# A change to a kernel

A Trainium2 kernel in raw Bass. Each change is traced through the code before it is run; then its result is given, and at the end why.

## The inputs

From the reference program:

~~~python
kernel_name = 'mk_sandwich_d1_jaxref_r4_8ac30d'
~~~

The reference program's inputs, by name, type and shape:

~~~text
L0_attn_x: float32 [4, 512, 512]
L0_attn_Wq: float32 [16, 32, 32]
L0_attn_Wdkv: float32 [16, 128, 32]
L0_attn_Wuk: float32 [16, 128, 32]
L0_attn_Wuv: float32 [16, 128, 32]
L0_attn_ln_g: float32 [16, 128]
L0_attn_ln_b: float32 [16, 128]
L0_attn_Wo_h: float32 [16, 32, 32]
L0_attn_Wo: float32 [512, 512]
L0_attn_bo: float32 [512]
L0_ffn_w_gate: int8 [512, 2048]
L0_ffn_w_up: int8 [512, 2048]
L0_ffn_w_down: int8 [2048, 512]
L0_ffn_s_gate: float32 [2048]
L0_ffn_s_up: float32 [2048]
L0_ffn_s_down: float32 [512]
~~~

## The kernel

This version passes the check below. Parts that the changes do not touch are left out, as marked.

~~~python
import math
from contextlib import ExitStack
import concourse.bass as bass
from concourse import mybir
P = 128
BATCH, SEQ, EMB = 4, 512, 512
HEADS, HD, LAT = 16, 32, 128
INTER = 2048
TOKENS = BATCH * SEQ
TILES = TOKENS // P
SEQ_TILES = SEQ // P
UNITS = BATCH * HEADS
GROUPS = EMB // P
GH = P // HD
ITILES = INTER // P
CHUNK = 512
CTILES = CHUNK // P
STACK = 3 * HD
EPS = 1e-5
QUADS = BATCH * GROUPS
ASLOTS = 11
X2_SCALE = 2048.0
KEY_BOUND = 256.0
VALUE_BOUND = 2048.0
LATENT_MAX = 11.5
FUSE_BOUND = 32000.0
RAW_BOUND = 2.0 ** 16
NEG = -1e30
EARLY = 2
SETUP_PE = ["mean", "wukT", "wuvT", "vecT", "bdqT", "bdoT", "A", "U", "G", "keybound", "valuebound", "M", "N",
            "keybias", "vb", "woT0", "woT1", "woT2", "woT3", "bo", "fuseT", "fuseall"]
SETUP_DVE = ["ones", "bdzero", "gmnzero", "Wc", "wukT", "vecT", "bdqT", "absA", "absU", "gA", "gU", "bounds",
             "M", "N", "bA", "bU", "keybias", "vb", "fusemax", "done", "fusered", "fusebound"]
SETUP_ACT = ["wuvT", "bdoT", "G", "woT0", "woT1", "woT2", "woT3", "bo"]
def nth(order, name):
    return order.index(name) + 1
class Step:
    def __init__(self, unit, loop, const):
        self.unit, self.loop, self.const = unit, loop, const
    def minus(self, lag):
        return Step(self.unit, self.loop, self.const - lag)
    def times(self, k, plus=0):
        whole = k * self.const + plus
        return whole if self.loop is None else self.loop * (k * self.unit) + whole
    @property
    def parity(self):
        return self.const % 2
    @property
    def slot(self):
        return self.const % 4
    @property
    def batch(self):
        q = self.const // self.unit
        return q if self.loop is None else self.loop + q
    @property
    def sub(self):
        return self.const % self.unit
def wait(eng, sem, value):
    if isinstance(value, int) and value <= 0:
        return
    eng.wait_ge(sem, value)
def wait_apart(eng, sem, value, tally):
    if isinstance(value, int) and value <= 0:
        return
    eng.wait_ge(sem, value)
    eng.sem_inc(tally, 1)
def pipelined(eng, n, unit, stages, peel=4):
    deepest = max(lag for lag, _ in stages)
    def step(s, base):
        for lag, fn in stages:
            at = s.minus(lag)
            if base is None or 0 <= base - lag < n:
                fn(at)
    for s in range(peel):
        step(Step(unit, None, s), s)
    with eng.Fori(peel // unit, n // unit) as loop:
        for u in range(unit):
            step(Step(unit, loop, u), None)
    for s in range(n, n + deepest):
        step(Step(unit, None, s), s)
def unrolled(n, stages):
    for s in range(n + max(lag for lag, _ in stages)):
        for lag, fn in stages:
            if 0 <= s - lag < n:
                fn(s - lag)
A_UNITS = [((a,), 3) for a in range(GH)] + [((a,), 2) for a in range(GH)] + [((0, 1), 1), ((2, 3), 1),
                                                                             ((0, 1, 2, 3), 0)]
A_COUNT = len(A_UNITS)
B_COUNT = 10
B_AT, C_AT, EVAC_AT = 17, ((0, 25), (1, 31), (3, 31), (2, 31)), 33
P_READY = {0: 4, 1: 8, 3: 8, 2: 10}
P_AT = {0: lambda a: (a, 0, 512), 1: lambda a: (4 + a, 0, 384), 3: lambda a: (4 + a, 384, 128),
        2: lambda a: (8 + a // 2, 256 * (a % 2), 256)}
LEAD = 9
MIX_AT = [99 + 11 * t for t in range(8)] + [185, 192, 199, 203, 207, 211, 215, 219]
FEED_AT = 194
DOWN_AT = FEED_AT + 2 * ITILES
SLOTS = DOWN_AT + 8
PAIRED = 9
def projection(slot, stages):
    step, at = divmod(slot + LEAD * ASLOTS, ASLOTS)
    for when, lag, fn in stages:
        if when == at and 0 <= step - lag < TILES:
            fn(step - lag)
def mixing(slot, stages):
    for at, fn in stages:
        for t in range(TILES):
            if slot == MIX_AT[t] + (at if t <= 8 else (at + 1) // 2):
                fn(t)
def feeding(slot, stages):
    for at, fn in stages:
        i, rest = divmod(slot - FEED_AT - at, 2)
        if rest == 0 and 0 <= i < ITILES:
            fn(i, i, i % 2)
def due(slot, at):
    n, rest = divmod(slot - at, ASLOTS)
    return n if rest == 0 and 0 <= n < QUADS else None
def block_kernel(nc, x, Wq, Wdkv, Wuk, Wuv, ln_g, ln_b, Wo_h, Wo, bo, w_gate, w_up, w_down,
                 s_gate, s_up, s_down, out):
    f32, f16, bf16 = mybir.dt.float32, mybir.dt.float16, mybir.dt.bfloat16
    ALU, ACT, AX = mybir.AluOpType, mybir.ActivationFunctionType, mybir.AxisListType
    ctx = ExitStack()
    with ctx:
        def sb(name, shape, dt):
            return ctx.enter_context(nc.sbuf_tensor(name, shape, dt))
        def sem(name):
            return ctx.enter_context(nc.semaphore(name))
# ... lines 128 to 142 left out
        NM = sb("NM", [P, 2, 2, GH * SEQ_TILES], f16)
        NMT = sb("NMT", [P, 2, HD], f16)
        Rc = sb("Rc", [P, SEQ // HD], f32)
        T1 = sb("T1", [P, SEQ], f32)
        RA = sb("RA", [P, SEQ], f32)
        GMN = sb("GMN", [P, GROUPS, 3, P], f32)
        WoT = sb("WoT", [P, GROUPS, EMB], f32)
        bo_all = sb("bo_all", [P, EMB], f32)
        sdown = sb("sdown", [P, EMB], f32)
        REG_W = sb("REG_W", [P, 3 * GROUPS * INTER], f16)
        V = sb("V", [P, TILES, HEADS, HD], f32)
        OT = sb("OT", [P, QUADS, SEQ], f32)
        STK = sb("STK", [P, 3, 2, GH, SEQ], f16)
        REG_P = sb("REG_P", [P, 2 * B_COUNT * 512], f32)
        SX = nc.dram_tensor("SX", (BATCH, P, 2 * GROUPS, SEQ), f16).ap()
        SK = nc.dram_tensor("SK", (QUADS, P, 2, SEQ), f16).ap()
        NMD = nc.dram_tensor("NMD", (2, P, HD), f16).ap()
        def flat(t):
            names = "abcd"[:len(t.shape) - 1]
            return t[(slice(None),) * len(t.shape)].rearrange(f"p {' '.join(names)} -> p ({' '.join(names)})") \
                if len(names) > 1 else t[:, :]
        def carve(t, start, shape, dt=f32):
            n = math.prod(shape)
            words = n if dt == f32 else n // 2
            f = flat(t)
            v = f[:, start:start + words] if t.dtype == f32 else f[:, 2 * start:2 * (start + words)].bitcast(f32)
            v = v if dt == f32 else v.bitcast(dt)
            names = "abcd"[:len(shape)]
            return v.rearrange(f"p ({' '.join(names)}) -> p {' '.join(names)}",
                               **{k: s for k, s in zip(names[1:], shape[1:])}) if len(shape) > 1 else v
# ... lines 173 to 200 left out
        w_gu = REG_W[:, 0:2 * GROUPS * INTER].rearrange("p (m k n) -> p m k n", m=2, k=GROUPS)
# ... lines 202 to 207 left out
        PS = ctx.enter_context(nc.psum_tensor("PS", [P, 8, 512], f32))
        def bank(n):
            return PS[:, n, :]
        def bank16(n):
            return PS[:, n, :].bitcast(f16)
        def diagonal(n, rows):
            return PS[rows, n, :].rearrange("p (g c) -> p g c", c=P)[:, :, rows]
        def by_head(ap):
            return ap.rearrange("p (h c) -> p h c", c=HD)
        def q_stack(n):
            return STK[:, n % 3, 0, :, :]
        def k_stack(n):
            return STK[:, n % 3, 1, :, :]
# ... lines 221 to 243 left out
        p_value_raw = sem("p_value_raw")
# ... lines 245 to 251 left out
        p_klo_ready = sem("p_klo_ready")
# ... lines 253 to 255 left out
        x_stored = [sem(f"x_stored{n}") for n in range(2)]
        k_stored = [sem(f"k_stored{n}") for n in range(2)]
# ... lines 258 to 273 left out
        o_scaled = sem("o_scaled")
        o_x_in = [sem(f"o_x_in{n}") for n in range(2)]
        o_proj_done = sem("o_proj_done")
        o_y_raw = sem("o_y_raw")
# ... lines 278 to 292 left out
        wgu_in = sem("wgu_in")
# ... lines 294 to 310 left out
        PRIMED = 2
        w_gate, w_up, w_down = (w.bitcast(mybir.dt.int8) for w in (w_gate, w_up, w_down))
        x_tiles = x.rearrange("b (s p) e -> p (b s) e", p=P)
        out_tiles = out.rearrange("b (s p) e -> p (b s) e", p=P)
        def gram_and_values(t):
            at = 4 if t < PAIRED else 6
            return PS[:, at:at + 2, :].rearrange("p n (h m c) -> p (n h) m c", h=2, m=2)
        def across(r):
            return r.unsqueeze(2).to_broadcast([P, HEADS, HD])
        def stored(eng, sems, n):
            eng.wait_ge(sems[n % 2], (n // 2 + 1) * 16)
        block = ctx.enter_context(nc.Block())
        @block.sync
        def _(sp):
# ... lines 325 to 338 left out
            def load_p_x(t):
                wait(sp, p_ln_ready, t - 3)
                sp.dma_start(p_x[:, t % 4, :], x_tiles[:, t, :]).then_inc(p_x_in[t % 4], 16)
            def next_p_x(t):
                if t >= 4:
                    load_p_x(t)
            def store_x(t):
                b, s = divmod(t, SEQ_TILES)
                sp.wait_ge(p_xlo_ready, t + 1)
                sp.dma_start(SX[b, :, :, P * s:P * s + P], p_xs[:, t % 2, :, :, :].rearrange("p g h c -> p (g h) c"))\
                    .then_inc(x_stored[t % 2], 16)
            def store_k(n):
                sp.wait_ge(p_klo_ready, n + 1)
                sp.dma_start(SK[n], p_ks[:, n % 2, :, :]).then_inc(k_stored[n % 2], 16)
            def load_stack(n):
                for parity in range(2):
                    sp.wait_ge(x_stored[parity], 32 * (n // GROUPS + 1))
                stored(sp, k_stored, n)
                wait(sp, b_done, B_COUNT * (n - 2))
                b, g = divmod(n, GROUPS)
                for stack, parts in ((0, (0, 1, 0)), (1, (0, 0, 1))):
                    for i, part in enumerate(parts):
                        src = SX[b, :, 2 * g + part, :] if stack == 0 else SK[n, :, part, :]
                        sp.dma_start(STK[HD * i:HD * i + HD, n % 3, stack, :, :],
                                     src.rearrange("(a d) t -> d a t", d=HD)).then_inc(stack_in[n % 3], 16)
            def negmax_out(n):
                sp.wait_ge(nm_ready, n + 1)
                if n >= 2:
                    sp.wait_ge(nm_in[(n - 2) % 3], 16 * ((n - 2) // 3 + 1))
                sp.dma_start(NMD[n % 2], NMT[:, n % 2, :]).then_inc(nm_out[n % 2], 16)
            def negmax_in(n):
                stored(sp, nm_out, n)
                wait(sp, b_done, B_COUNT * (n - 2))
                sp.dma_start(q_stack(n)[STACK:STACK + 2, :, :].rearrange("p a (s j i) -> p (a s) j i", s=SEQ_TILES, i=HD),
                             NMD[n % 2].rearrange("(j p r) i -> p r j i", j=4, p=2)).then_inc(nm_in[n % 3], 16)
            for t in range(4):
                load_p_x(t)
            def load_o_x(t):
                if t == 0:
                    sp.wait_ge(p_ln_ready, TILES)
                wait(sp, o_x1_raw, t - 1)
                sp.dma_start(o_x[:, t % 2, :], x_tiles[:, t, :]).then_inc(o_x_in[t % 2], 16)
# ... lines 381 to 384 left out
            sp.sem_inc(chunk_stored, 1)
            with sp.Fori(0, BATCH) as c:
                for u in range(CTILES):
                    sp.wait_ge(out_ready, c * CTILES + (u + 2))
# ... lines 389 to 391 left out
                sp.sem_inc(chunk_stored, 1)
            sp.wait_ge(out_stored, 16 * TILES)
        @block.gpsimd
        def _(pool):
# ... lines 396 to 398 left out
            for m in (ident, ident16, identb):
                pool.affine_select(out=m[:, :], in_=m[:, :], compare_op=ALU.not_equal, fill=1.0, base=0,
                                   pattern=[[-1, P]], channel_multiplier=1).then_inc(consts_ready, 1)
            pool.affine_select(out=maskb[:, :], in_=maskb[:, :], compare_op=ALU.is_ge, fill=NEG, base=0,
                               pattern=[[-1, P]], channel_multiplier=1).then_inc(consts_ready, 1)
            pool.wait_ge(consts_ready, 9)
# ... lines 405 to 408 left out
            def x_scale(t):
                st = small[:, t % 4, :]
                pool.wait_ge(p_stats, t + 1)
                pool.tensor_tensor(st[:, 9:10], st[:, 8:9], halfneg[:, :], ALU.pow).then_inc(p_rstd, 1)
            def x_low(t):
                pool.wait_ge(p_xhi_ready, t + 1)
                pool.tensor_tensor(p_xs[:, t % 2, :, 1, :], p_xT[:, t % 2, :, :], p_xs[:, t % 2, :, 0, :],
                                   ALU.subtract).then_inc(p_xlo_ready, 1)
            def inverse(t):
                pool.wait_ge(p_var_eps, t + 1)
                pool.tensor_tensor(p_nw[:, t % 4, 1, :], p_nw[:, t % 4, 0, :], halfneg[:, :].to_broadcast([P, HEADS]),
                                   ALU.pow).then_inc(p_inverse, 1)
            def scaled_x(t):
                pool.wait_ge(p_inverse, t + 1)
                pool.tensor_tensor(by_head(p_ln[:, t % 4, :]), by_head(p_ln[:, t % 4, :]), across(p_nw[:, t % 4, 1, :]),
                                   ALU.mult).then_inc(p_scaled, 1)
            def value(t):
                pool.wait_ge(p_value_raw, t + 1)
                pool.tensor_tensor(V[:, t, :, :], V[:, t, :, :], across(p_nw[:, t % 4, 1, :]), ALU.mult)\
                    .then_inc(p_value_ready, 1)
            def causal(n, k):
                pool.wait_ge(b_exp, B_COUNT * n + k + 1)
                p = prob[:, n % 2, k, :]
                if k < 4:
                    p, blocks = p[:, 0:P], [[1, P]]
                elif k < 8:
                    p, blocks = p.rearrange("p (i c) -> p i c", c=P)[:, 0:4:3, :], [[0, 2], [1, P]]
                else:
                    p, blocks = p.rearrange("p (i c) -> p i c", c=P)[:, 0:4:2, :], [[0, 2], [1, P]]
                pool.affine_select(out=p, in_=p, compare_op=ALU.is_ge, fill=0.0, base=0, pattern=blocks,
                                   channel_multiplier=-1).then_inc(b_ready, 1)
            def scaled(n):
                pool.wait_ge(o_copied, n + 1)
                pool.wait_ge(s_spread, n + 1)
                pool.tensor_tensor(OT[:, n, :], OT[:, n, :], RA[:, :], ALU.mult).then_inc(o_scaled, 1)
            def load_gate_up():
                for parity in range(2):
                    pool.wait_ge(k_stored[parity], 16 * QUADS // 2)
                    pool.wait_ge(x_stored[parity], 16 * TILES // 2)
                for m, w in enumerate((w_gate, w_up)):
                    pool.dma_start(w_gu[:, m, :, :], w.rearrange("(k p) n -> p k n", p=P)).then_inc(wgu_in, 16)
            def load_down():
                pool.wait_ge(c_done, QUADS)
                pool.wait_ge(b_done, B_COUNT * QUADS)
                for h in range(2):
                    pool.dma_start(w_dn[h], w_down.rearrange("(h i p) n -> h p i n", h=2, p=P)[h]).then_inc(wdn_in, 16)
            def y_scale(t):
                st = small[:, t % 4, 16:]
                pool.wait_ge(o_y_stats, t + 1)
                pool.tensor_tensor(st[:, 9:10], st[:, 8:9], halfneg[:, :], ALU.pow).then_inc(o_y_rstd, 1)
            def x1_scale(t):
                st = small[:, t % 4, 32:]
                pool.wait_ge(o_x1_stats, t + 1)
                pool.tensor_tensor(st[:, 9:10], st[:, 8:9], halfneg[:, :], ALU.pow).then_inc(o_x1_rstd, 1)
            def x2_low(t):
                pool.wait_ge(o_hi_ready, t + 1)
                pool.tensor_tensor(o_parts[:, t % 2, 1, :], o_x2[:, t % 2, :], o_parts[:, t % 2, 0, :],
                                   ALU.subtract).then_inc(o_lo_ready, 1)
            def fused_low(n, i, u):
                pool.wait_ge(fhi_ready, n + (1 + PRIMED))
                pool.tensor_tensor(fused[:, 1, bass.ds(i, 1), :].rearrange("p a t -> p (a t)"), f_prod[:, u, :],
                                   fused[:, 0, bass.ds(i, 1), :].rearrange("p a t -> p (a t)"),
                                   ALU.subtract).then_inc(flo_ready, 1)
            pool.sem_inc(flo_ready, PRIMED)
            for slot in range(-LEAD * ASLOTS, SLOTS):
                n, k = divmod(slot - B_AT - 1, ASLOTS)
                if 0 <= n < QUADS and k < B_COUNT:
                    causal(n, k)
                projection(slot, [(1, 3, value), (3, 0, x_scale), (4, 2, x_low), (7, 2, inverse), (8, 2, scaled_x)])
                n = due(slot, EVAC_AT + 3)
                if n is not None:
                    scaled(n)
                mixing(slot, [(5, y_scale), (9, x1_scale), (12, x2_low)])
                feeding(slot, [(4, fused_low)])
                if slot == 14 * ASLOTS:
                    load_gate_up()
                if slot == FEED_AT + 10:
                    load_down()
            def finish(c):
                for u in range(CTILES):
                    t = c * CTILES + u
                    st = small[:, u % 2, 64:]
                    wait_apart(pool, y_stats, t + 1, tally)
                    pool.tensor_scalar(st[:, 8:9], st[:, 7:8], EPS, None, ALU.add).then_inc(y_pool, 1)
                    pool.wait_ge(y_pool, t * 2 + 1)
                    pool.wait_ge(y_ln, t + 1)
                    pool.tensor_tensor(st[:, 9:10], st[:, 8:9], halfneg[:, :], ALU.pow).then_inc(y_pool, 1)
                    wait_apart(pool, y_pool, t * 2 + 2, tally)
                    pool.tensor_scalar(st[:, 10:11], st[:, 6:7], st[:, 9:10], -1.0, ALU.mult, ALU.mult)\
                        .then_inc(y_rstd, 1)
            finish(0)
            with pool.Fori(1, BATCH) as c:
                with pool.Fori(0, ITILES // 2) as j:
                    for u in range(2):
                        fused_low(c * ITILES + (j * 2 + u), j * 2 + u, u)
                finish(c)
        @block.scalar
        def _(act):
# ... lines 507 to 516 left out
            for k in range(GROUPS):
                act.wait_ge(setup_pe, nth(SETUP_PE, f"woT{k}"))
                act.activation(WoT[:, k, :], bank(6 + k % 2), ACT.Copy, scale=kscale[:, 3:4]).then_inc(setup_act, 1)
            def ln(t):
                st = small[:, t % 4, :]
                act.wait_ge(p_shift, t + 1)
                wait(act, p_sT_done, t - 3)
                act.activation(p_ln[:, t % 4, :], p_x[:, t % 4, :], ACT.Identity,
                               scale=st[:, 9:10], bias=st[:, 10:11]).then_inc(p_ln_ready, 1)
            def xT(t):
                act.wait_ge(p_T_done, t + 1)
                wait(act, p_GN_done, t - 1)
                wait(act, p_xlo_ready, t - 1)
                act.activation(p_xT[:, t % 2, :, :].rearrange("p g c -> p (g c)"), bank(6), ACT.Copy)\
                    .then_inc(p_xT_ready, 1)
            def x_high(t):
                act.wait_ge(p_xT_ready, t + 1)
                if t >= 2:
                    stored(act, x_stored, t - 2)
                act.activation(p_xs[:, t % 2, :, 0, :], p_xT[:, t % 2, :, :], ACT.Copy).then_inc(p_xhi_ready, 1)
            def value_raw(t):
                act.wait_ge(p_prod_ready, t + 1)
                act.activation(V[:, t, :, :].rearrange("p (g a) d -> p g (a d)", g=GROUPS), gram_and_values(t)[:, :, 1, :],
                               ACT.Copy).then_inc(p_value_raw, 1)
            def scaled_xT(t):
                b, s = divmod(t, SEQ_TILES)
                act.wait_ge(p_sT_done, t + 1)
                wait(act, p_K_done, GROUPS * (b - 1))
                act.activation(p_xsT[:, b % 2, :, P * s:P * s + P], bank(7).rearrange("p (g c) -> p g c", c=P),
                               ACT.Copy).then_inc(p_xsT_ready, 1)
            def key_high(n):
                act.wait_ge(p_K_done, n + 1)
                if n >= 2:
                    stored(act, k_stored, n - 2)
                act.activation(p_ks[:, n % 2, 0, :], bank(6), ACT.Identity,
                               bias=keybiasT[:, n % GROUPS:n % GROUPS + 1]).then_inc(p_khi_ready, 1)
            def bo_total(t):
                if t == 0:
                    act.wait_ge(setup_pe, nth(SETUP_PE, "bo"))
                    act.activation(bo_all[:, :], bank(0), ACT.Copy).then_inc(setup_act, 1)
            def exps(n, k):
                v = B_COUNT * n + k
                act.wait_ge(b_done, v + 1)
                wait(act, c_done, n - 1)
                act.activation(prob[:, n % 2, k, :], bank(2 + v % 2), ACT.Exp, scale=kscale[:, 2:3])\
                    .then_inc(b_exp, 1)
            def copied(n):
                act.wait_ge(c_done, n + 1)
                act.activation(OT[:, n, :], bank(4), ACT.Copy).then_inc(o_copied, 1)
            def y_norm(t):
                st = small[:, t % 4, 16:]
                act.wait_ge(o_y_shift, t + 1)
                act.activation(o_y[:, t % 2, :], o_y[:, t % 2, :], ACT.Identity,
                               scale=st[:, 9:10], bias=st[:, 10:11]).then_inc(o_y_ln, 1)
            def x2_high(t):
                act.wait_ge(o_x2_ready, t + 1)
                wait(act, o_x2T_done, t - 1)
                act.activation(o_parts[:, t % 2, 0, :], o_x2[:, t % 2, :], ACT.Copy).then_inc(o_hi_ready, 1)
            def x2_T(t):
                b, s = divmod(t, SEQ_TILES)
                act.wait_ge(o_x2T_done, t + 1)
                act.activation(x2T[:, GROUPS * b:GROUPS * b + GROUPS, s, :, :],
                               bank16(7).rearrange("p (h k c) -> p k h c", h=2, c=P), ACT.Copy).then_inc(o_x2T_ready, 1)
            def silu(n, i, u):
                act.wait_ge(gate_done, n + 1)
                act.wait_ge(fuse_ready, n + 1)
                act.activation(f_silu[:, u, :], bank(u), ACT.Silu, scale=sgate[:, bass.ds(i, 1)]).then_inc(silu_ready, 1)
            def fused_high(n, i, u):
                act.wait_ge(fuse_ready, n + (1 + PRIMED))
                act.activation(fused[:, 0, bass.ds(i, 1), :].rearrange("p a t -> p (a t)"),
                               f_prod[:, u, :], ACT.Copy).then_inc(fhi_ready, 1)
# ... lines 588 to 590 left out
            for slot in range(-LEAD * ASLOTS, SLOTS):
# ... lines 592 to 600 left out
                if slot == FEED_AT + 3:
                    act.wait_ge(c_done, QUADS)
                feeding(slot, [(1, silu), (3, fused_high)])
            def finish(c):
                for u in range(CTILES):
                    st = small[:, u % 2, 64:]
                    act.wait_ge(y_rstd, c * CTILES + (u + 1))
                    act.activation(f_y[:, u % 2, :], f_y[:, u % 2, :], ACT.Identity,
                                   scale=st[:, 9:10], bias=st[:, 10:11]).then_inc(y_ln, 1)
# ... lines 610 to 619 left out
        def _(dve):
            links = [0]
            def link(ins):
                links[0] += 1
                ins.then_inc(setup_chain, 1)
                dve.wait_ge(setup_chain, links[0])
            def absolute(out, a):
                return dve.scalar_tensor_tensor(out, a, -1.0, a, ALU.mult, ALU.max)
            def x_stats(t):
                st = small[:, t % 4, :]
                dve.wait_ge(p_x_in[t % 4], (t // 4 + 1) * 16)
                wait(dve, p_ln_ready, t - 3)
                dve.bn_stats(st[:, 0:6], p_x[:, t % 4, :]).then_inc(p_stats_chain, 1)
            def x_aggregate(t):
                st = small[:, t % 4, :]
                dve.wait_ge(p_stats_chain, 2 * t + 1)
                dve.bn_aggr(st[:, 6:8], st[:, 0:6]).then_inc(p_stats_chain, 1)
            def x_var_eps(t):
                st = small[:, t % 4, :]
                dve.wait_ge(p_stats_chain, 2 * t + 2)
                dve.tensor_scalar(st[:, 8:9], st[:, 7:8], EPS, None, ALU.add).then_inc(p_stats, 1)
            def x_shift(t):
                st = small[:, t % 4, :]
                dve.wait_ge(p_rstd, t + 1)
                dve.tensor_scalar(st[:, 10:11], st[:, 6:7], st[:, 9:10], -1.0, ALU.mult, ALU.mult)\
                    .then_inc(p_shift, 1)
            def later(stage):
                return lambda t: None if t < EARLY else stage(t)
# ... lines 648 to 698 left out
            link(absolute(scratch[:, 0:16], scratch[:, 0:16]))
            dve.tensor_reduce(scratch[:, 16:17], scratch[:, 0:16], AX.X, ALU.max).then_inc(setup_dve, 1)
            dve.sem_inc(setup_dve, 1)
            def product(t):
                dve.wait_ge(p_GN_done, t + 1)
                wait(dve, p_var_ready, t)
                dve.tensor_tensor(p_prod.rearrange("p (g c) -> p g c", c=P), gram_and_values(t)[:, :, 0, :],
                                  p_ln[:, t % 4, :].rearrange("p (g c) -> p g c", c=P), ALU.mult)\
                    .then_inc(p_prod_ready, 1)
            def variance(t):
                dve.wait_ge(p_prod_ready, t + 1)
                wait(dve, p_inverse, t - 3)
                dve.tensor_reduce(p_nw[:, t % 4, 0, :], by_head(p_prod), AX.X, ALU.add).then_inc(p_var_ready, 1)
            def var_eps(t):
                dve.wait_ge(p_var_ready, t + 1)
                a = p_nw[:, t % 4, 0, :]
                dve.tensor_scalar(a, a, 0.0, EPS, ALU.max, ALU.add).then_inc(p_var_eps, 1)
            def key_low(n):
                dve.wait_ge(p_khi_ready, n + 1)
                dve.scalar_tensor_tensor(p_ks[:, n % 2, 1, :], bank(6), keybiasT[:, n % GROUPS:n % GROUPS + 1],
                                         p_ks[:, n % 2, 0, :], ALU.add, ALU.subtract).then_inc(p_klo_ready, 1)
            def fuse_limits(t):
                if t == 0:
                    dve.wait_ge(setup_pe, nth(SETUP_PE, "fuseT"))
                    dve.tensor_reduce(scratch[0:1, 17:18], bank(1)[0:1, 0:P], AX.X, ALU.max).then_inc(setup_dve, 1)
                if t == 1:
                    dve.wait_ge(setup_pe, nth(SETUP_PE, "fuseall"))
                    dve.tensor_scalar(scratch[:, 18:19], bank(2)[:, 0:1], 1e-30, RAW_BOUND ** 2 / FUSE_BOUND,
                                      ALU.max, ALU.mult).then_inc(setup_dve, 1)
                if t == 2:
                    dve.wait_ge(setup_dve, nth(SETUP_DVE, "fusebound"))
# ... lines 730 to 734 left out
            def maxima(n, j):
                u = A_COUNT * n + j
                heads, s = A_UNITS[j]
                w = (s + 1) * P
                dve.wait_ge(a_done, u + 1)
                if j == 0:
                    wait(dve, nm_chain, 2 * n - 2)
                dve.tensor_reduce(rowmax[:, n % 2, heads[0]:heads[-1] + 1, s],
                                  PS[:, u % 2, 0:len(heads) * w].rearrange("p (i c) -> p i c", c=w),
                                  AX.X, ALU.max).then_inc(a_read, 1)
            def negmax(n):
                top = rowmax[:, n % 2, :, :].rearrange("p a s -> p (a s)")
                dve.wait_ge(a_read, A_COUNT * (n + 1))
                wait(dve, nm_ready, n - 1)
                dve.tensor_scalar(NM[:, n % 2, 0, :], top, -1.0, None, ALU.mult).then_inc(nm_chain, 1)
                dve.wait_ge(nm_chain, 2 * n + 1)
                dve.scalar_tensor_tensor(NM[:, n % 2, 1, :], top, -1.0, NM[:, n % 2, 0, :],
# ... lines 752 to 757 left out
            def sums_T(n):
                dve.wait_ge(c_done, n + 1)
                wait(dve, s_inverse, n)
                dve.transpose(T1[:, :], bank(5)).then_inc(s_T, 1)
            def sums_inverse(n):
                dve.wait_ge(s_T, n + 1)
                wait(dve, s_spread, n)
                dve.reciprocal(Rc[:, :], T1[:, :].rearrange("p (j c) -> p j c", c=HD)[:, :, 0]).then_inc(s_inverse, 1)
            def sums_spread(n):
                dve.wait_ge(s_inverse, n + 1)
                wait(dve, o_scaled, n)
                dve.transpose(RA[:, :].rearrange("p (j c) -> p j c", c=HD),
                              Rc[:, :].unsqueeze(2).to_broadcast([P, SEQ // HD, HD])).then_inc(s_spread, 1)
            def y(t):
                if t == 0:
                    dve.wait_ge(p_ln_ready, TILES)
                dve.wait_ge(o_proj_done, t + 1)
                wait(dve, o_x1_raw, t - 1)
                dve.tensor_tensor(o_y[:, t % 2, :], bank(6), bo_all[:, :], ALU.add)\
                    .then_inc(o_y_raw, 1)
            def y_bn(t):
                dve.wait_ge(o_y_raw, t + 1)
                dve.bn_stats(small[:, t % 4, 16:22], o_y[:, t % 2, :]).then_inc(o_y_chain, 1)
            def y_aggregate(t):
                dve.wait_ge(o_y_chain, 2 * t + 1)
                dve.bn_aggr(small[:, t % 4, 22:24], small[:, t % 4, 16:22]).then_inc(o_y_chain, 1)
            def y_var_eps(t):
                dve.wait_ge(o_y_chain, 2 * t + 2)
                dve.tensor_scalar(small[:, t % 4, 24:25], small[:, t % 4, 23:24], EPS, None, ALU.add)\
                    .then_inc(o_y_stats, 1)
            def y_mean_shift(t):
                st = small[:, t % 4, 16:]
                dve.wait_ge(o_y_rstd, t + 1)
                dve.tensor_scalar(st[:, 10:11], st[:, 6:7], st[:, 9:10], -1.0, ALU.mult, ALU.mult)\
                    .then_inc(o_y_shift, 1)
            def x1_sum(t):
                dve.wait_ge(o_x_in[t % 2], (t // 2 + 1) * 16)
                dve.wait_ge(o_y_ln, t + 1)
                dve.tensor_tensor(x1[:, t, :], o_y[:, t % 2, :], o_x[:, t % 2, :], ALU.add).then_inc(o_x1_raw, 1)
            def x1_bn(t):
                dve.wait_ge(o_x1_raw, t + 1)
                dve.bn_stats(small[:, t % 4, 32:38], x1[:, t, :]).then_inc(o_x1_chain, 1)
            def x1_aggregate(t):
                dve.wait_ge(o_x1_chain, 2 * t + 1)
                dve.bn_aggr(small[:, t % 4, 38:40], small[:, t % 4, 32:38]).then_inc(o_x1_chain, 1)
            def x1_var_eps(t):
                dve.wait_ge(o_x1_chain, 2 * t + 2)
                dve.tensor_scalar(small[:, t % 4, 40:41], small[:, t % 4, 39:40], EPS, X2_SCALE ** -2,
                                  ALU.add, ALU.mult).then_inc(o_x1_stats, 1)
            def x1_mean_shift(t):
                st = small[:, t % 4, 32:]
                dve.wait_ge(o_x1_rstd, t + 1)
                dve.tensor_scalar(st[:, 10:11], st[:, 6:7], st[:, 9:10], -1.0, ALU.mult, ALU.mult)\
                    .then_inc(o_x1_shift, 1)
            def x2(t):
                st = small[:, t % 4, 32:]
                dve.wait_ge(o_x1_shift, t + 1)
                wait(dve, o_lo_ready, t - 1)
                if t == 0:
                    dve.wait_ge(p_sT_done, TILES)
                dve.tensor_scalar(o_x2[:, t % 2, :], x1[:, t, :], st[:, 9:10],
                                  st[:, 10:11], ALU.mult, ALU.add).then_inc(o_x2_ready, 1)
            def fuse(n, i, u):
                dve.wait_ge(up_done, n + 1)
                dve.wait_ge(silu_ready, n + (1 + PRIMED))
                dve.wait_ge(flo_ready, n + 1)
                dve.scalar_tensor_tensor(f_prod[:, u, :], bank(2 + u), sup[:, bass.ds(i, 1)], f_silu[:, u, :],
                                         ALU.mult, ALU.mult).then_inc(fuse_ready, 1)
# ... lines 826 to 844 left out
            def finish(c):
                def add_residual(u):
                    t = c * CTILES + u
                    dve.wait_ge(y_ln, t + (1 + PRIMED))
                    dve.tensor_tensor(f_out[:, u, :], f_y[:, u % 2, :],
                                      x1[:, bass.ds(t, 1), :].rearrange("p a e -> p (a e)"), ALU.add)\
                        .then_inc(out_ready, 1)
                dve.wait_ge(chunk_stored, c + 1)
                for u in range(CTILES):
                    t = c * CTILES + u
                    st = small[:, u % 2, 64:]
                    dve.wait_ge(out_ready, c * CTILES + (max(u - 1, 0) + 1))
                    dve.wait_ge(down_done, t + 2)
                    dve.tensor_tensor(f_y[:, u % 2, :], bank(4 + u % 2), sdown[:, :], ALU.mult)\
                        .then_inc(y_read, 1)
                    dve.wait_ge(y_read, t + (1 + PRIMED))
                    dve.bn_stats(st[:, 0:6], f_y[:, u % 2, :]).then_inc(y_chain, 1)
                    wait_apart(dve, y_chain, t + 1, tally)
                    dve.bn_aggr(st[:, 6:8], st[:, 0:6]).then_inc(y_stats, 1)
                    if u:
                        add_residual(u - 1)
                add_residual(CTILES - 1)
# ... lines 867 to 873 left out
        def _(pe):
            def transposes(n, src):
                for g in range(GROUPS):
                    last = pe.transpose(PS[:, n, P * g:P * g + P], src(g), ident[:, :])
                last.then_inc(setup_pe, 1)
            def products(n, lhs, rhs):
                for g in range(GROUPS):
                    last = pe.matmul(PS[:, n, P * g:P * g + P], lhs(g), rhs(g), start=True, stop=True)
                last.then_inc(setup_pe, 1)
            def tile_of(m):
                return lambda g: m[:, P * g:P * g + P]
            def group_of(m):
                return lambda g: m[:, g, :]
# ... lines 887 to 922 left out
            def xln_T(t):
                pe.wait_ge(p_ln_ready, t + 1)
                wait(pe, p_xT_ready, t)
                wait(pe, p_klo_ready, t - 5)
                if t > PAIRED:
                    pe.wait_ge(p_value_raw, t)
                for g in range(GROUPS):
                    last = pe.transpose(PS[:, 6, P * g:P * g + P], p_ln[:, t % 4, P * g:P * g + P], ident[:, :])
                last.then_inc(p_T_done, 1)
            def gram_values(t):
                pe.wait_ge(p_xT_ready, t + 1)
                wait(pe, p_value_raw, t)
                if t >= PAIRED:
                    pe.wait_ge(p_xsT_ready, t - 1)
                out = gram_and_values(t).rearrange("p g m c -> p g (m c)")
                for g in range(GROUPS):
                    last = pe.matmul(out[:, g, :], p_xT[:, t % 2, g, :], GMN[:, g, 0:3:2, :], start=True, stop=True)
                last.then_inc(p_GN_done, 1)
            def scaled_T(t):
                pe.wait_ge(p_scaled, t + 1)
                wait(pe, p_xsT_ready, t)
                if PAIRED <= t + 1 < TILES:
                    pe.wait_ge(p_value_raw, t + 2)
                for g in range(GROUPS):
                    last = pe.transpose(PS[:, 7, P * g:P * g + P], p_ln[:, t % 4, P * g:P * g + P], ident[:, :])
                last.then_inc(p_sT_done, 1)
            def keys(n):
                b, g = divmod(n, GROUPS)
                pe.wait_ge(p_xsT_ready, SEQ_TILES * (b + 1))
                pe.wait_ge(p_xT_ready, min(n + 6, TILES))
                wait(pe, p_klo_ready, n)
                wait(pe, o_y_raw, n - 10)
                if PAIRED <= n + 5 < TILES:
                    pe.wait_ge(p_value_raw, n + 6)
                pe.matmul(bank(6), GMN[:, g, 1, :], p_xsT[:, b % 2, g, :], start=True, stop=True).then_inc(p_K_done, 1)
            def leftovers(t):
                if t == 0:
                    pe.wait_ge(rows_in, 32)
                    pe.matmul(bank(0), ones[0:1, :], bo_all[0:1, :], start=True, stop=False)
                    for g in range(GROUPS):
                        last = pe.matmul(bank(0), vb_sb[:, g, :], WoT[:, g, :], start=False, stop=(g == GROUPS - 1))
                    last.then_inc(setup_pe, 1)
                    pe.transpose(bank(1)[0:1, 0:P], scratch[:, 16:17], ident[:, :]).then_inc(setup_pe, 1)
                if t == 1:
                    pe.wait_ge(setup_dve, nth(SETUP_DVE, "fusered"))
                    pe.matmul(bank(2)[:, 0:1], ones[0:1, :], scratch[0:1, 17:18], start=True, stop=True)\
                        .then_inc(setup_pe, 1)
            pe.wait_ge(setup_dve, nth(SETUP_DVE, "done"))
            pe.wait_ge(setup_act, nth(SETUP_ACT, "woT3"))
            def scores(n, j):
# ... lines 973 to 980 left out
                wait(pe, a_read, u - 1)
                for i, a in enumerate(heads):
                    pe.matmul(PS[:, u % 2, w * i:w * i + w], q_stack(n)[0:STACK, a, P * s:P * s + P],
                              k_stack(n)[0:STACK, a, 0:w], start=(i == 0), stop=False)
# ... lines 985 to 987 left out
            def shifted(n, k):
# ... lines 989 to 998 left out
                elif k < 8:
                    a = k - 4
                    pe.matmul(ps[:, 0:384], key[rows, a, P:2 * P], q[rows, a, P:SEQ], start=True, stop=False)
                    last = pe.matmul(ps[:, 384:512], key[rows, a, 3 * P:SEQ], q[rows, a, 3 * P:SEQ],
                                     start=False, stop=True)
                else:
                    for i in range(2):
                        a = 2 * (k - 8) + i
# ... lines 1007 to 1009 left out
            def weighted(n, t):
                b, g = divmod(n, GROUPS)
                pe.wait_ge(b_ready, B_COUNT * n + P_READY[t])
                if t == 0:
                    pe.wait_ge(p_value_ready, SEQ_TILES * (b + 1))
                    pe.wait_ge(p_value_raw, PAIRED)
                    wait(pe, o_copied, n)
                    wait(pe, s_T, n)
                for part in range(2):
                    for a in range(GH):
                        k, at, w = P_AT[t](a)
                        stationary = V[:, SEQ_TILES * b + t, GH * g + a, :] if part == 0 else ones[:, 0:HD]
                        last = pe.matmul(PS[HD * a:HD * a + HD, 4 + part, SEQ - w:SEQ], stationary,
                                         prob[:, n % 2, k, at:at + w], start=(t == 0), stop=(t == 2))
                if t == C_AT[-1][0]:
                    last.then_inc(c_done, 1)
            def project(t):
                b, s = divmod(t, SEQ_TILES)
                pe.wait_ge(o_scaled, GROUPS * (b + 1))
                wait(pe, o_y_raw, t)
                pe.wait_ge(p_klo_ready, min(t + 11, QUADS))
                pe.wait_ge(p_value_raw, TILES)
                for g in range(GROUPS):
                    last = pe.matmul(bank(6), OT[:, GROUPS * b + g, P * s:P * s + P], WoT[:, g, :],
                                     start=(g == 0), stop=(g == GROUPS - 1))
                last.then_inc(o_proj_done, 1)
            def x2_transposes(t):
                pe.wait_ge(o_lo_ready, t + 1)
                wait(pe, o_x2T_ready, t)
                pe.wait_ge(p_xsT_ready, TILES)
                for part in range(2):
                    for k in range(GROUPS):
                        at = P * (part * GROUPS + k)
                        last = pe.transpose(bank16(7)[:, at:at + P], o_parts[:, t % 2, part, P * k:P * k + P],
                                            ident16[:, :])
                last.then_inc(o_x2T_done, 1)
            def hidden(m, n, i, u, c):
                pe.wait_ge((silu_ready, fuse_ready)[m], n + 1)
                for k in range(GROUPS):
                    for part in range(2):
                        last = pe.matmul(bank(2 * m + u).rearrange("p (s t) -> p s t", t=P),
                                         w_gu[:, m, k, bass.ds(i * P, P)],
                                         x2T[:, bass.ds(c * GROUPS + k, 1), :, part, :].rearrange("p a s t -> p (a s) t"),
                                         start=(k == 0 and part == 0), stop=(k == GROUPS - 1 and part == 1))
                last.then_inc((gate_done, up_done)[m], 1)
            def gate(n, i, u):
                if n == 0:
                    pe.wait_ge(wgu_in, 32)
                    pe.wait_ge(o_x2T_ready, CTILES)
                    pe.wait_ge(a_read, A_COUNT * QUADS)
                    pe.wait_ge(b_exp, B_COUNT * QUADS)
                hidden(0, n, i, u, 0)
            def up(n, i, u):
                hidden(1, n, i, u, 0)
            def down(c, u):
                pe.wait_ge(y_read, c * CTILES + (u + 1))
                for i in range(ITILES):
                    if u == 0 and i in (0, ITILES - 2, ITILES - 1):
                        pe.wait_ge(flo_ready, c * ITILES + (max(i + 1, ITILES - 2) + PRIMED))
                    for part in range(2):
                        last = pe.matmul(bank(4 + u % 2), fused[:, part, i, P * u:P * u + P],
                                         w_dn[i // (ITILES // 2)][:, i % (ITILES // 2), :],
                                         start=(i == 0 and part == 0), stop=(i == ITILES - 1 and part == 1))
                last.then_inc(down_done, 1)
            pe.sem_inc(down_done, 1)
            for slot in range(-LEAD * ASLOTS, SLOTS):
                n, j = divmod(slot, ASLOTS)
                if 0 <= n < QUADS:
                    scores(n, j)
                projection(slot, [(1, 2, gram_values), (2, 3, leftovers), (5, 7, keys), (7, 3, scaled_T), (9, 1, xln_T)])
                n, k = divmod(slot - B_AT, ASLOTS)
                if 0 <= n < QUADS and k < B_COUNT:
                    shifted(n, k)
                for t, at in C_AT:
                    n = due(slot, at)
                    if n is not None:
                        weighted(n, t)
                mixing(slot, [(0, project), (14, x2_transposes)])
                feeding(slot, [(0, gate), (1, up)])
                u, rest = divmod(slot - DOWN_AT, 2)
                if rest == 0 and 0 <= u < CTILES:
                    if u == 0:
                        pe.wait_ge(wdn_in, 32)
                        pe.wait_ge(o_copied, QUADS)
                        pe.wait_ge(s_T, QUADS)
                    down(0, u)
            pe.wait_ge(o_x2T_ready, TILES)
            with pe.Fori(1, BATCH) as c:
                with pe.Fori(0, ITILES // 2) as j:
                    for u in range(2):
                        for m in range(2):
                            hidden(m, c * ITILES + (j * 2 + u), j * 2 + u, u, c)
                for u in range(CTILES):
                    down(c, u)
_INS = ["L0_attn_x", "L0_attn_Wq", "L0_attn_Wdkv", "L0_attn_Wuk", "L0_attn_Wuv", "L0_attn_ln_g", "L0_attn_ln_b",
        "L0_attn_Wo_h", "L0_attn_Wo", "L0_attn_bo", "L0_ffn_w_gate", "L0_ffn_w_up", "L0_ffn_w_down",
        "L0_ffn_s_gate", "L0_ffn_s_up", "L0_ffn_s_down"]
def kernel(**inputs):
    import numpy as np
    import concourse.bacc as bacc
    from concourse.bass_utils import run_bass_kernel_spmd
    nc = bacc.Bacc("TRN2", target_bir_lowering=False, num_devices=1)
    arrays, args = {}, []
    for name in _INS:
# ... lines 1114 to 1117 left out
        args.append(nc.dram_tensor(f"in_{name}", a.shape, mybir.dt.from_np(a.dtype), kind="ExternalInput").ap())
    args.append(nc.dram_tensor("out_x", (BATCH, SEQ, EMB), mybir.dt.float32, kind="ExternalOutput").ap())
    block_kernel(nc, *args)
    r = run_bass_kernel_spmd(nc, [arrays], core_ids=[0])
    return r.results[0]["out_x"]
~~~

## The check

Each version is built for the chip and then run in the instruction-level simulator with its race detector on. The run must end, and the outputs must be finite and agree with the reference within bounds. A version can fail by a data race, a semaphore race, a deadlock, NaN or inf, wrong values, a read of memory that it has not written, or a refusal by the build. The simulator fills memory that was never written with NaN and refuses most reads of bytes that still belong to an earlier tile. The race detector takes semaphore waits and drains, with what follows from them, as order. Queue order serves between TensorE's matmuls and transposes, except in the row-tile case below; on another engine it does not order a compute instruction's write after an earlier compute instruction's read, whatever the distance. It also counts as data races, when nothing orders them, two engines on one PSUM bank and 32-partition quadrant, reads included; two matmuls from different row tiles of one tiling mode into one bank and quadrant; and two Pool instructions in which different Q7 cores both read or both write the same 16 partitions, the cores being counted from each operand's start partition. A wait on an engine's compute instruction covers its earlier compute instructions. Most reads of SBUF or PSUM bytes last written under another tensor's name are refused, padding included.

## Change 1, to the kernel above

~~~diff
--- before.py
+++ after.py
@@ -34,27 +34,6 @@
 SETUP_ACT = ["wuvT", "bdoT", "G", "woT0", "woT1", "woT2", "woT3", "bo"]
 def nth(order, name):
     return order.index(name) + 1
-class Step:
-    def __init__(self, unit, loop, const):
-        self.unit, self.loop, self.const = unit, loop, const
-    def minus(self, lag):
-        return Step(self.unit, self.loop, self.const - lag)
-    def times(self, k, plus=0):
-        whole = k * self.const + plus
-        return whole if self.loop is None else self.loop * (k * self.unit) + whole
-    @property
-    def parity(self):
-        return self.const % 2
-    @property
-    def slot(self):
-        return self.const % 4
-    @property
-    def batch(self):
-        q = self.const // self.unit
-        return q if self.loop is None else self.loop + q
-    @property
-    def sub(self):
-        return self.const % self.unit
 def wait(eng, sem, value):
     if isinstance(value, int) and value <= 0:
         return
@@ -64,20 +43,6 @@
         return
     eng.wait_ge(sem, value)
     eng.sem_inc(tally, 1)
-def pipelined(eng, n, unit, stages, peel=4):
-    deepest = max(lag for lag, _ in stages)
-    def step(s, base):
-        for lag, fn in stages:
-            at = s.minus(lag)
-            if base is None or 0 <= base - lag < n:
-                fn(at)
-    for s in range(peel):
-        step(Step(unit, None, s), s)
-    with eng.Fori(peel // unit, n // unit) as loop:
-        for u in range(unit):
-            step(Step(unit, loop, u), None)
-    for s in range(n, n + deepest):
-        step(Step(unit, None, s), s)
 def unrolled(n, stages):
     for s in range(n + max(lag for lag, _ in stages)):
         for lag, fn in stages:
@@ -92,7 +57,8 @@
 P_AT = {0: lambda a: (a, 0, 512), 1: lambda a: (4 + a, 0, 384), 3: lambda a: (4 + a, 384, 128),
         2: lambda a: (8 + a // 2, 256 * (a % 2), 256)}
 LEAD = 9
-MIX_AT = [99 + 11 * t for t in range(8)] + [185, 192, 199, 203, 207, 211, 215, 219]
+MIX_AT = [99 + 11 * t for t in range(8)] + [184, 188, 193, 199, 205, 209, 213, 217]
+GATE_UP_AT = [154 + 4 * n for n in range(2 * GROUPS)]
 FEED_AT = 194
 DOWN_AT = FEED_AT + 2 * ITILES
 SLOTS = DOWN_AT + 8
@@ -105,7 +71,7 @@
 def mixing(slot, stages):
     for at, fn in stages:
         for t in range(TILES):
-            if slot == MIX_AT[t] + (at if t <= 8 else (at + 1) // 2):
+            if slot == MIX_AT[t] + (at if t < 8 else (at + 1) // 2):
                 fn(t)
 def feeding(slot, stages):
     for at, fn in stages:
@@ -441,12 +407,13 @@
                 pool.wait_ge(o_copied, n + 1)
                 pool.wait_ge(s_spread, n + 1)
                 pool.tensor_tensor(OT[:, n, :], OT[:, n, :], RA[:, :], ALU.mult).then_inc(o_scaled, 1)
-            def load_gate_up():
-                for parity in range(2):
-                    pool.wait_ge(k_stored[parity], 16 * QUADS // 2)
-                    pool.wait_ge(x_stored[parity], 16 * TILES // 2)
-                for m, w in enumerate((w_gate, w_up)):
-                    pool.dma_start(w_gu[:, m, :, :], w.rearrange("(k p) n -> p k n", p=P)).then_inc(wgu_in, 16)
+            def load_gate_up(n):
+                m, k = divmod(n, GROUPS)
+                if n == 0:
+                    for parity in range(2):
+                        pool.wait_ge(k_stored[parity], 16 * QUADS // 2)
+                        pool.wait_ge(x_stored[parity], 16 * TILES // 2)
+                pool.dma_start(w_gu[:, m, k, :], (w_gate, w_up)[m][P * k:P * k + P, :]).then_inc(wgu_in, 16)
             def load_down():
                 pool.wait_ge(c_done, QUADS)
                 pool.wait_ge(b_done, B_COUNT * QUADS)
@@ -480,8 +447,8 @@
                     scaled(n)
                 mixing(slot, [(5, y_scale), (9, x1_scale), (12, x2_low)])
                 feeding(slot, [(4, fused_low)])
-                if slot == 14 * ASLOTS:
-                    load_gate_up()
+                if slot in GATE_UP_AT:
+                    load_gate_up(GATE_UP_AT.index(slot))
                 if slot == FEED_AT + 10:
                     load_down()
             def finish(c):
@@ -1023,16 +990,17 @@
                                          prob[:, n % 2, k, at:at + w], start=(t == 0), stop=(t == 2))
                 if t == C_AT[-1][0]:
                     last.then_inc(c_done, 1)
-            def project(t):
+            def project(t, g):
                 b, s = divmod(t, SEQ_TILES)
-                pe.wait_ge(o_scaled, GROUPS * (b + 1))
-                wait(pe, o_y_raw, t)
-                pe.wait_ge(p_klo_ready, min(t + 11, QUADS))
-                pe.wait_ge(p_value_raw, TILES)
-                for g in range(GROUPS):
-                    last = pe.matmul(bank(6), OT[:, GROUPS * b + g, P * s:P * s + P], WoT[:, g, :],
-                                     start=(g == 0), stop=(g == GROUPS - 1))
-                last.then_inc(o_proj_done, 1)
+                if g == 0:
+                    pe.wait_ge(o_scaled, GROUPS * (b + 1))
+                    wait(pe, o_y_raw, t)
+                    pe.wait_ge(p_klo_ready, min(t + 11, QUADS))
+                    pe.wait_ge(p_value_raw, TILES)
+                last = pe.matmul(bank(6), OT[:, GROUPS * b + g, P * s:P * s + P], WoT[:, g, :],
+                                 start=(g == 0), stop=(g == GROUPS - 1))
+                if g == GROUPS - 1:
+                    last.then_inc(o_proj_done, 1)
             def x2_transposes(t):
                 pe.wait_ge(o_lo_ready, t + 1)
                 wait(pe, o_x2T_ready, t)
@@ -1054,7 +1022,7 @@
                 last.then_inc((gate_done, up_done)[m], 1)
             def gate(n, i, u):
                 if n == 0:
-                    pe.wait_ge(wgu_in, 32)
+                    pe.wait_ge(wgu_in, 32 * GROUPS)
                     pe.wait_ge(o_x2T_ready, CTILES)
                     pe.wait_ge(a_read, A_COUNT * QUADS)
                     pe.wait_ge(b_exp, B_COUNT * QUADS)
@@ -1084,7 +1052,7 @@
                     n = due(slot, at)
                     if n is not None:
                         weighted(n, t)
-                mixing(slot, [(0, project), (14, x2_transposes)])
+                mixing(slot, [(g, lambda t, g=g: project(t, g)) for g in range(GROUPS)] + [(14, x2_transposes)])
                 feeding(slot, [(0, gate), (1, up)])
                 u, rest = divmod(slot - DOWN_AT, 2)
                 if rest == 0 and 0 <= u < CTILES:
~~~

### Trace

1. Hunks in order.
 - `Step` and `pipelined` are deleted.
 - `MIX_AT[8:]` becomes 184, 188, 193, 199, 205, 209, 213, 217. `GATE_UP_AT` = 154, 158, ..., 182 is new.
 - `mixing` halves offsets for t = 8 too.
 - `load_gate_up(n)` becomes eight DMAs into `w_gu[:, m, k, :]`, semaphore `wgu_in`, with the storage waits only at n = 0. Its call site changes.
 - `project(t, g)` issues one matmul per call into bank 6. `gate` waits for `32 * GROUPS`. The PE `mixing` list gets g = 0..3 and then (14, `x2_transposes`).

2. Deleted names. No printed line calls `pipelined` or builds a `Step`. The engine loops use plain Python slots, and the later chunks use `Fori` variables with arithmetic. `unrolled` stays. Use in omitted lines cannot be checked.

3. Weight DMAs. n = 0 gives m = 0, k = 0 at slot 154, n = 3 gives (0,3) at 166, n = 4 gives (1,0) at 170, and n = 7 gives (1,3) at 182. The source `w[P*k:P*k+P, :]` is [128, 2048] and the destination is `w_gu[:, m, k, :]`, also [128, 2048]. This is the same mapping as "(k p) n -> p k n". The int8 to fp16 cast stays on the Pool queue, where the Trainium skill places casting DMAs.

4. Do DMAs 1 to 7 lack protection against the old `REG_W` contents? They follow DMA 0 in Pool's program, and Pool passed the `k_stored` and `x_stored` waits before issuing it. Each counter must reach 128 for all 8 stores of its parity, and nothing resets them. Later issue cannot reach bytes earlier than the old version did. The carve lines are left out, but the union of bytes and the waits are unchanged.

5. Count: 8 * 16 = 128 = `32 * GROUPS`. Only the full total is waited for, so shared increments in flight do not matter: 128 needs every completion. `gate(0)` at slot 194 follows the last issue at 182, and Pool's issue needs nothing from gate. `load_down` at 204 uses its own semaphore.

6. Piece order of `project`. For t = 0 the slots are 99, 100, 101, 102. For t = 7 they are 176 to 179. For t = 8, (at+1)//2 gives 0, 1, 1, 2: slots 184, 185, 185, 186. `mixing` has stages as its outer loop, so g = 1 precedes g = 2 in slot 185. For t = 15 they are 217, 218, 218, 219. The `g=g` default binds each g correctly. The minimum spacing is 4, so no two t interleave their pieces.

7. Does anything else write bank 6 inside an open group? `keys(n)` sits at slot 11(n-2)+5, residue 5, ending at 159 for n = 16 exclusive, so the last real one is n = 15 at 148. Pieces use residues 0 to 3 while keys exist. `xln_T` ends at 7*11+9 = 86. `gram_values` on banks 6 and 7 ends at 8*11+1 = 89. `scaled_T` and `x2_transposes` use bank 7. Scores use 0/1, shifted 2/3, weighted 4/5. A start flag clears written-bits only in its own bank, so bank 6 keeps accumulating across the interleaved matmuls.

8. Readers of bank 6. Before project(t), keys up to n = t+10 have been issued, and the g = 0 wait `min(t + 11, QUADS)` covers their readers. keys(t+11) at 99+11t+5 waits `o_y_raw` ≥ t+1, which covers `y(t)`. `y` waits for `o_proj_done`, now incremented on g = 3 only; TensorE matmuls complete in program order, so it covers all four.

9. Can the delayed `o_proj_done` create a cycle? For t < 8 it comes at M+3 where it was M. `y(t)` blocks DVE until then. PE on its way passes scores(M+1..M+3), which need `maxima` up to score M+1; weighted(n, 0) at 25+11n = M+3, placed before `mixing`, needs `s_T` of n-1; and shifted needs ACT. The DVE slot table is left out. Pool's `y_scale` at offset 5 puts `y` somewhere between 1 and 5. Evacuation starts at EVAC_AT, residue 0, with `scaled` at +3 after three DVE stages, which suggests `sums_T` at M. If `maxima(u)` is issued in slot u, or `y` at offset 2 or more with maxima one slot behind, scores(M+3) is satisfied. Only `y` at offset 1 with maxima one slot behind would lock. The printed lines do not show that pair, so this stays an unproven hazard.

10. The same question for t ≥ 8: scores ended at slot 175, so no `a_read` dependence of scores remains. up(n) at 195+2n needs `fuse_ready` n+1, and with two primed that is fuse(n-2), issued several slots earlier. No printed loop there.

11. Old stage order against the new t = 8 timing. x2_transposes(7) is at 190, (8) at 191, (9) at 195. x1_scale(7) is at 185, (8) at 189. x2_low(7) is at 188, (8) at 190. y_scale(8) is at 187, between x1_scale(7) and x2_low(7), and its input does not depend on x2_low(7). All stages stay monotone in t for offsets up to 17.

12. Reuse of small statistics and `o_y`. `x1_bn(t)` rewrites slot t%4 last read by x2(t-4). x2(t-2) waits `o_lo_ready` ≥ t-3, which implies x2(t-4) completed. With offsets near 11 and 8, for t = 9, x2(7) is at 187 before x1_bn(9) near 192; with two steps of 4, the separation is still positive. The chain counts 2t+1 need aggregate(t-1) before bn(t): at spacing 4, as in the old tail, this holds. y(t) still waits on `o_x1_raw`.

13. Attention output readiness. project(12) moves to 205 and needs `o_scaled` 16; scaled(15) is Pool slot 36+165 = 201, and its PE producer, weighted(15, 2), is at 196. No inversion. project(8) at 184 needs 12; scaled(11) is at 157. The last x2_transposes is at 224, below SLOTS = 234.

14. Weighing. No certain race, wrong value or count error appears. The riskiest new access is the bank 6 accumulation held open over four slots; the residue table, with keys at 5, and `wait(pe, o_y_raw, n - 10)` close it. The remaining doubt is a deadlock through DVE's unseen slot placement. The forecast is a pass.

Verdict before the run: it passes the check (chance of passing: 77 in 100).

### Result

The version passed the check. It also gave the right result on a Trainium2 chip.

## Why change 1 passed

A near version deadlocked:

~~~text
DeadlockException: Deadlock detected!
simulate(): machine quiescent with 11 timeline(s) still parked — deadlock:
  Core 0: PE waits for ACT, ACT waits for PE.
  The program has branches, so an instruction said to be still to come may never run.
  Core 0: PE is stuck at I-6404 (EventSemaphore, just before kernel.py:1011): o_x2T_ready (Sem182) is 8 and must be >= 9. ACT I-2205 (Activation, kernel.py:545) would add 1, but ACT is stuck at it; 7 more instructions would add to it.
[cut]
~~~

From that version to this one:

~~~diff
--- before.py
+++ after.py
@@ -58,5 +58,5 @@
         2: lambda a: (8 + a // 2, 256 * (a % 2), 256)}
 LEAD = 9
-MIX_AT = [99 + 11 * t for t in range(8)] + [182, 187, 193, 199, 205, 209, 213, 217]
+MIX_AT = [99 + 11 * t for t in range(8)] + [184, 188, 193, 199, 205, 209, 213, 217]
 GATE_UP_AT = [154 + 4 * n for n in range(2 * GROUPS)]
 FEED_AT = 194
@@ -72,5 +72,5 @@
     for at, fn in stages:
         for t in range(TILES):
-            if slot == MIX_AT[t] + (at if t <= 8 else (at + 1) // 2):
+            if slot == MIX_AT[t] + (at if t < 8 else (at + 1) // 2):
                 fn(t)
 def feeding(slot, stages):
~~~

PE issues `x2_transposes` in slot order. Call t runs `wait(pe, o_x2T_ready, t)`, so calls must be issued in rising t. The delicate point is the seam in `MIX_AT`, where offsets change from whole to halved.

Here x2_transposes(7) is at 176 + 14 = 190. `if t < 8 else (at + 1) // 2` with 184 and 188 puts (8) at 191 and (9) at 195.

The near version had 182 and 187 with `t <= 8`: (8) at 182 + 14 = 196, (9) at 187 + 7 = 194. Call 9 came first and needed `o_x2T_ready` 9. Eight evacuations had finished, and the ninth in ACT's queue, `x2_T(9)` (at 187 + 8 = 195, ahead of `x2_T(8)` at 182 + 15 = 197), waits for calls 8 and 9, neither of which the blocked PE has issued. The message says this: "is 8 and must be >= 9", with PE and ACT waiting for each other.

Both edited lines matter: `t < 8` with 182 gives 189, ahead of (7) at 190; 184 with `t <= 8` gives 198, after (9) at 195 (neither run). The passing kernel's 185 and 192 put both at 199, where `for t in range(TILES)` issues 8 first.

The rule comes from the code and the message: a wait must not precede, on its own queue, the work its increment depends on.

The split projection holds too: its four matmuls stay in g order, and no printed writer of bank 6 falls between them.

The trace in hindsight. Step 11 decided it: 190, 191, 195, and the bound of 17. Recounted, 176 + at stays at or below 184 + (at + 1) // 2 through 17. Step 14 ranks the bank 6 accumulation as riskiest, while the near run broke at the order step 11 checks. 

Step 9 guessed the unseen DVE slots for `maxima`, `y` and `sums_T`; the pass shows that no deadlock arises there. Step 10's "several slots earlier" and step 12's offsets "near 11 and 8" also rest on unseen DVE placements; the run ended and the detector reported no race. Step 2's doubt about omitted uses of `Step` and `pipelined` is settled by the build succeeding.

To carry over. When a hand-written slot table changes where its offset rule switches, compute the slot of each stage's tiles on both sides of the switch. Check that a stage whose wait depends on the previous tile is still issued in tile order.
